# A change to a kernel

A Trainium2 kernel in Tile for eight cores. Each change is traced through the code before it is run; then its result is given, and at the end why.

## The inputs

From the reference program:

~~~python
kernel_name = 'mk_decoder_postln_d1_seqx_r8_621461'
~~~

The reference program's inputs, by name, type and shape, before any split over the cores:

~~~text
x: bfloat16 [128, 64, 128]
ctx_1024: bfloat16 [128, 64, 128]
L0_attn_Wq: bfloat16 [128, 128]
L0_attn_Wk: bfloat16 [128, 128]
L0_attn_Wv: bfloat16 [128, 128]
L0_attn_Wo: bfloat16 [128, 128]
L0_attn_bo: bfloat16 [128]
L0_ffn_gate: bfloat16 [128, 8]
L0_ffn_experts_w1: bfloat16 [8, 128, 512]
L0_ffn_experts_w2: bfloat16 [8, 512, 128]
L0_ffn_experts_w3: bfloat16 [8, 128, 512]
~~~

## The kernel

This version passes the check below.

~~~python
import math
import numpy as np
import ml_dtypes
import concourse.bass as bass
from concourse import mybir
from concourse.libnrt import PhysicalAddress, get_dma_mask_from_physical, logical_to_physical_core_id
F32 = mybir.dt.float32
F16 = mybir.dt.float16
BF16 = mybir.dt.bfloat16
ACT = mybir.ActivationFunctionType
ALU = mybir.AluOpType
AX = mybir.AxisListType
def input_shard_spec():
    s = ("core_a", "core_b", "hbm")
    return {"x": (s, None, None), "ctx_1024": (s, None, None)}
def V(ap, dims, off=0):
    return bass.AP(ap.tensor, ap.offset + off, [list(ap.ap[0])] + [list(d) for d in dims])
def _tables():
    d, half, S, H = 8, 4, 64, 16
    base = (np.arange(0, d, 2) + 0.4 * d) / (1.4 * d)
    pos = np.arange(S)
    sc = base[None] ** (pos / 512.0)[:, None]
    inv = 1 / 10000.0 ** (np.arange(half) / half)
    sn = pos[:, None] * inv[None]
    g = 1 - np.exp(np.linspace(math.log(1 / 32), math.log(1 / 512), H))
    def tab(s, sign):
        sin = np.repeat(np.sin(sn) * s, 2, -1)
        cos = np.repeat(np.cos(sn) * s, 2, -1)
        gp = g[None, :] ** (sign * pos[:, None])
        c = gp[:, :, None] * cos[:, None, :]
        s_ = gp[:, :, None] * sin[:, None, :]
        s_[:, :, 0::2] *= -1
        return c.reshape(S, 128), s_.reshape(S, 128)
    cq, sq = tab(sc, 1)
    ck, sk = tab(1 / sc, -1)
    t = np.concatenate([cq, sq, ck, sk], 1)
    return np.concatenate([t, t], 0).astype(np.float32)
def _consts():
    p = np.arange(128)
    e8 = np.arange(8)
    maskq = ((p[:, None] % 64) // 8 == e8).astype(np.float32)
    maskv = (p[:, None] // 16 == e8).astype(np.float32)
    tabs = _tables()
    f32k = tabs[:, 256:512]
    lt = np.repeat(128.0 * (e8[None] < e8[:, None]), 3, 1)
    off = 896 - 128.0 * e8
    route = np.concatenate(
        [[128.5, 256.5, 384.5], np.concatenate([lt, off[:, None]], 1).reshape(-1), (off[None] + 128.0 * e8[:7, None]).reshape(-1)]
    )
    f32 = np.concatenate(
        [maskq, maskv, np.tile(e8, (128, 1)), np.eye(128), tabs[:, 0:256], np.tile(route, (128, 1))], 1
    ).astype(np.float32)
    q = np.arange(128)
    tril = ((p[:, None] // 64 == q // 64) & (p[:, None] % 64 <= q % 64)).astype(np.float32)
    c = np.arange(128)
    sel = [
        p[:, None] % 64 == n3 * 32 + (2 * hi + c // 64) * 8 + (c % 64) // 8 for n3 in range(2) for hi in range(2)
    ]
    f16 = np.concatenate([np.eye(128), -np.eye(128), tril, maskv], 1).astype(np.float16)
    sel = np.concatenate(sel, 1).astype(np.float16)
    before = p[:, None] < c
    tok = p[:, None] + 128 * np.arange(4)
    tok = tok % 4 * 128 + tok // 4
    disp = np.concatenate([before, np.tile(np.arange(512), (128, 1)), np.repeat(tok, 2, 1), np.tile(np.tile(e8, 4), (128, 1))], 1).astype(np.float16)
    b16 = np.concatenate([np.eye(128), np.eye(128) - 1.0 / 128.0], 1).astype(ml_dtypes.bfloat16)
    return f32k, f32, f16, sel, b16, disp
def kernel(tc, ins, outs):
    nc = tc.nc
    x, ctx, out = ins["x"], ins["ctx_1024"], outs[0]
    dk, d32, d16, dsel, db16, ddisp = (nc.inline_tensor(c, name=f"const{i}") for i, c in enumerate(_consts()))
    ISQ = 1.0 / math.sqrt(8.0)
    with tc.tile_pool(name="sb", bufs=1) as sb, tc.tile_pool(name="wk", bufs=3) as wk, tc.tile_pool(
        name="hp", bufs=4
    ) as hp, tc.tile_pool(name="yp", bufs=6) as yp, tc.tile_pool(
        name="pb", bufs=1, space=bass.MemoryType.PSUM
    ) as pb:
        turn = [0, 5]
        def bank(dt=F32, n=512, k=None):
            if k is None:
                k = turn[0] % turn[1]
                turn[0] += 1
            return pb.tile([128, n], dt, tag=f"b{k}", name=f"b{k}")
        zz = sb.tile([128, 512], BF16, name="zz")
        nc.vector.memset(zz[:], 0.0)
        xs = sb.tile([128, 8, 128], BF16, name="xs")
        cs = sb.tile([128, 8, 128], BF16, name="cs")
        tk = sb.tile([128, 256], F32, name="tk")
        k32 = sb.tile([128, 667], F32, name="k32")
        k16 = sb.tile([128, 392], F16, name="k16")
        ksel = sb.tile([128, 4, 128], F16, name="ksel")
        kb = sb.tile([128, 256], BF16, name="kb")
        wq = sb.tile([128, 4, 128], BF16, name="wq")
        bo = sb.tile([128, 1], BF16, name="bo")
        gate = sb.tile([128, 8], BF16, name="gate")
        wall = sb.tile([128, 8, 1536], BF16, name="wall")
        kd = sb.tile([128, 680], F16, name="kd")
        nc.sync.dma_start(out=xs[:], in_=x[:, :, :].rearrange("b s d -> (b s) d").rearrange("(p k) d -> p k d", k=8))
        nc.scalar.dma_start(out=kb[:], in_=db16[:])
        nc.sync.dma_start(out=wq[:, 0, :], in_=ins["L0_attn_Wq"][:, :])
        nc.scalar.dma_start(out=wq[:, 1, :], in_=ins["L0_attn_Wk"][:, :])
        nc.sync.dma_start(out=wq[:, 2, :], in_=ins["L0_attn_Wv"][:, :])
        nc.scalar.dma_start(out=k16[:], in_=d16[:])
        nc.sync.dma_start(out=tk[:], in_=dk[:])
        nc.gpsimd.dma_start(out=cs[:], in_=ctx[:, :, :].rearrange("(j a) s d -> (a s) j d", a=2))
        nc.sync.dma_start(out=k32[:], in_=d32[:])
        nc.sync.dma_start(out=wq[:, 3, :], in_=ins["L0_attn_Wo"][:, :])
        nc.sync.dma_start(out=bo[:], in_=ins["L0_attn_bo"][:].unsqueeze(1))
        nc.sync.dma_start(out=ksel[:], in_=dsel[:].rearrange("p (a b) -> p a b", a=4))
        nc.sync.dma_start(out=gate[:], in_=ins["L0_ffn_gate"][:, :])
        nc.sync.dma_start(out=wall[:, :, 0:512], in_=ins["L0_ffn_experts_w1"][:, :, :].rearrange("e h i -> h e i"))
        nc.sync.dma_start(out=wall[:, :, 512:1024], in_=ins["L0_ffn_experts_w3"][:, :, :].rearrange("e h i -> h e i"))
        for e in range(8):
            nc.sync.dma_start(
                out=wall[:, e, 1024:1536].rearrange("p (c h) -> p c h", c=4),
                in_=ins["L0_ffn_experts_w2"][e].rearrange("(c p) h -> p c h", p=128),
            )
        nc.sync.dma_start(out=kd[:], in_=ddisp[:])
        slots = tc.dram_tile([1920, 130], F16, name="slots")
        nc.sync.dma_start(
            out=slots[:, :].rearrange("(p k) c -> p k c", k=15), in_=V(zz[:].bitcast(F16), [[0, 15], [1, 130]])
        )
        before, iota512, tok = kd[:, 0:128], kd[:, 128:640], kd[:, 640:648]
        e32 = kd[:, 648:680]
        thr, lt128, end8 = k32[:, 408:411], k32[:, 411:611], k32[:, 611:667]
        ident, cent = kb[:, 0:128], kb[:, 128:256]
        id16, neg16, tril, maskv16 = k16[:, 0:128], k16[:, 128:256], k16[:, 256:384], k16[:, 384:392]
        maskq, maskv, iota8, id32 = k32[:, 0:8], k32[:, 8:16], k32[:, 16:24], k32[:, 24:152]
        tabs = [k32[:, 152:280], k32[:, 280:408], tk[:, 0:128], tk[:, 128:256]]
        def xpos(eng, src, c, s, dst2, j0, n, nm):
            t1 = sb.tile([128, n, 128], F32, name=nm + "1")
            t2 = sb.tile([128, n, 128], F32, name=nm + "2")
            eng.tensor_tensor(t1[:], V(src, [[128, n], [1, 128]]), V(c, [[0, n], [1, 128]]), ALU.mult)
            for o in range(2):
                eng.tensor_tensor(
                    V(t2[:], [[128, n], [2, 64]], o), V(src, [[128, n], [2, 64]], 1 - o), V(s, [[0, n], [2, 64]], o), ALU.mult
                )
            d0 = V(dst2[:], [[16, 16 * n], [1, 8]], 256 * j0)
            eng.tensor_tensor(d0, V(t1[:], [[8, 16 * n], [1, 8]]), V(t2[:], [[8, 16 * n], [1, 8]]), ALU.add)
            eng.tensor_copy(V(dst2[:], [[16, 16 * n], [1, 8]], 256 * j0 + 8), d0)
        def stats(aps, mv):
            st = wk.tile([128, 4, 6], F32, name="st")
            for i, ap in enumerate(aps):
                nc.vector.bn_stats(st[:, i], ap)
            for i in range(len(aps)):
                nc.vector.bn_aggr(mv[:, 2 * i : 2 * i + 2], st[:, i])
        def rstd(mv, n):
            rs = wk.tile([128, 8], F32, name="rs")
            nc.gpsimd.tensor_scalar(rs[:, 0:n], V(mv, [[2, n]], 1), 1e-5, None, ALU.add)
            nc.gpsimd.tensor_tensor(rs[:, 0:n], rs[:, 0:n], mhalf[:, 0:n], ALU.pow)
            return rs
        kp = sb.tile([128, 64, 32], F16, name="kp")
        xT = sb.tile([128, 1024], BF16, name="xT")
        wT = sb.tile([128, 384], BF16, name="wT")
        woC = sb.tile([128, 128], F16, name="woC")
        qk = sb.tile([128, 32, 8, 8], F16, name="qk")
        vs = sb.tile([128, 8, 8, 16], F16, name="vs")
        qT = sb.tile([128, 64, 16], F16, name="qT")
        qbd = sb.tile([128, 64, 8, 16], F16, name="qbd")
        vT = sb.tile([128, 128, 8], F16, name="vT")
        vbd = sb.tile([128, 128, 8, 8], F16, name="vbd")
        P = sb.tile([128, 8, 2, 8, 16], F16, name="P")
        m = sb.tile([128, 128], F16, name="m")
        PT = sb.tile([128, 16, 128], F16, name="PT")
        r16 = sb.tile([128, 128], F16, name="r16")
        rT = sb.tile([128, 128], F16, name="rT")
        O = sb.tile([128, 8, 2, 16, 4], F16, name="O")
        k2 = sb.tile([128, 8, 16, 16], F16, name="k2")
        q2 = sb.tile([128, 8, 16, 16], F16, name="q2")
        W = sb.tile([128, 8, 1024], F16, name="W")
        U = sb.tile([128, 8, 1024], F16, name="U")
        mhalf = sb.tile([128, 8], F32, name="mhalf")
        ss = sb.tile([128, 8], F32, name="ss")
        eps = sb.tile([128, 1], F32, name="eps")
        sq = sb.tile([128, 128], BF16, name="sq")
        x2 = sb.tile([128, 8, 128], F32, name="x2")
        x2T = sb.tile([128, 1024], F16, name="x2T")
        x2L = sb.tile([128, 1024], F16, name="x2L")
        tw = sb.tile([128, 4, 8], F32, name="tw")
        xrow = sb.tile([128, 4, 2, 130], F16, name="xrow")
        ones = sb.tile([128, 128], F16, name="ones")
        ohs = sb.tile([128, 4, 8], F16, name="ohs")
        slot = sb.tile([128, 2, 4], mybir.dt.int32, name="slot")
        edi = sb.tile([128, 8], mybir.dt.int32, name="edi")
        tokw = sb.tile([128, 15, 2], F32, name="tokw")
        def make_w(eng, j):
            eng.tensor_tensor(
                V(W[:], [[128, 8], [8, 16], [1, 8]], 1024 * j), V(k2[:], [[1, 8], [16, 16], [1, 8]], 256 * j),
                V(cs[:], [[0, 8], [8, 16], [1, 8]], 128 * j), ALU.mult,
            )
        def make_u(j, ks=None):
            for b in range(2):
                t = bank(k=ks and ks[b])
                nc.tensor.matmul(t[:], tril, W[:, j, 512 * b : 512 * b + 512], start=True, stop=True)
                nc.scalar.copy(U[:, j, 512 * b : 512 * b + 512], t[:])
        def warm(n):
            t = bank(k=7)
            for _ in range(n):
                nc.tensor.matmul(t[:], zz[:, 0:128], zz[:], start=True, stop=True)
        with tc.manual_schedule():
            nc.vector.memset(kp[:], 0.0)
            nc.gpsimd.memset(mhalf[:], -0.5)
            nc.gpsimd.memset(ones[:], 1.0)
            nc.gpsimd.memset(eps[:], 1e-5)
            warm(7)
            for g in range(2):
                t = bank(BF16, 1024)
                for k in range(4):
                    nc.tensor.transpose(t[:, 128 * k : 128 * k + 128], xs[:, 4 * g + k, :], ident)
                cp = nc.scalar.copy if g else nc.vector.tensor_copy
                cp(V(xT[:], [[8, 128], [1, 4]], 4 * g), V(t[:], [[1, 128], [128, 4]]))
            t = bank(BF16, 1024)
            for i in range(2):
                nc.tensor.transpose(t[:, 128 * i : 128 * i + 128], wq[:, i, :], ident)
            nc.vector.tensor_copy(wT[:, 0:256], t[:, 0:256])
            for j in range(0, 8, 2):
                t = bank()
                for i in range(2):
                    nc.tensor.matmul(
                        t[:, 256 * i : 256 * i + 256], xT[:, 128 * (j + i) : 128 * (j + i) + 128], wT[:, 0:256],
                        start=True, stop=True,
                    )
                cp = nc.vector.tensor_copy if j % 4 else nc.scalar.copy
                cp(V(qk[:], [[8, 2], [64, 32], [1, 8]], 8 * j), V(t[:], [[256, 2], [8, 32], [1, 8]]))
            t = bank(BF16, 1024)
            nc.tensor.transpose(t[:, 0:128], wq[:, 2, :], ident)
            nc.scalar.copy(V(wT[:, 256:384], [[16, 8], [1, 16]]), V(t[:, 0:128], [[1, 8], [8, 16]]))
            tq, tk_ = bank(F16, 1024), bank(F16, 1024)
            for w, t in enumerate((tq, tk_)):
                for h in range(16):
                    for a in range(2):
                        src = V(qk[64 * a : 64 * a + 64], [[1, 64]], 1024 * w + 64 * h)
                        nc.tensor.transpose(
                            t[64 * a : 64 * a + 64, 64 * h : 64 * h + 64], src, id16[64 * a : 64 * a + 64, 64 * a : 64 * a + 64]
                        )
            tv = [bank(), bank()]
            for u in range(8):
                nc.tensor.matmul(
                    tv[u // 4][:, 128 * (u % 4) : 128 * (u % 4) + 128], V(xT[:], [[8, 128]], u), wT[:, 256:384], start=True, stop=True
                )
            nc.vector.tensor_copy(qT[:], V(tq[:], [[1, 64], [64, 16]]))
            for a in range(2):
                nc.scalar.copy(kp[64 * a : 64 * a + 64, :, 16 * a : 16 * a + 16], V(tk_[64 * a : 64 * a + 64], [[1, 64], [64, 16]]))
            for i in range(2):
                nc.scalar.copy(V(vs[:], [[16, 4], [128, 8], [1, 16]], 64 * i), V(tv[i][:], [[128, 4], [16, 8], [1, 16]]))
            for j in range(8):
                nc.vector.tensor_scalar(qbd[:, :, j, :], qT[:], maskq[:, j : j + 1], None, ALU.mult)
            ya = [bank(k=5), bank(k=6)]
            for b in range(2):
                nc.tensor.matmul(ya[b][:], V(bo[:], [[0, 128]]), V(cent, [[0, 4], [1, 128]]), start=True, stop=False, skip_group_check=True)
                for jj in range(4):
                    j = 4 * b + jj
                    nc.tensor.matmul(
                        ya[b][:, 128 * jj : 128 * jj + 128], xT[:, 128 * j : 128 * j + 128], cent, start=False, stop=False, skip_group_check=True
                    )
            warm(4)
            t = bank()
            nc.tensor.matmul(t[:, 0:128], wq[:, 3, :], cent, start=True, stop=True)
            tvt = bank(F16, 1024)
            for d in range(8):
                nc.tensor.transpose(tvt[:, 128 * d : 128 * d + 128], V(vs[:], [[1, 128]], 128 * d), id16)
            nc.scalar.copy(vT[:], V(tvt[:], [[1, 128], [128, 8]]))
            nc.scalar.copy(woC[:], t[:, 0:128])
            warm(2)
            for g in range(4):
                xpos(nc.gpsimd, cs[:, 2 * g : 2 * g + 2], tabs[2], tabs[3], k2, 2 * g, 2, f"kk{g}")
            for j in range(3):
                make_w(nc.gpsimd, j)
            sc = [bank() for _ in range(4)]
            for b in range(4):
                for s in range(16):
                    nc.tensor.matmul(
                        V(sc[b][:], [[128, 2], [1, 16]], (s // 8) * 256 + (s % 8) * 16),
                        qbd[:, 16 * b + s].rearrange("p a b -> p (a b)"), kp[:, 16 * b + s, :],
                        start=(s == 0), stop=False, skip_group_check=True,
                    )
            def vb(eng, u, hf=None):
                o, i = vbd[:, :, u, :], vT[:]
                if hf is not None:
                    o, i = V(vbd[:], [[512, 16], [64, 4], [1, 8]], 256 * hf + 8 * u), V(vT[:], [[64, 16], [8, 4], [1, 8]], 32 * hf)
                if eng is nc.scalar:
                    eng.activation(o, i, ACT.Copy, scale=maskv[:, u : u + 1])
                else:
                    eng.tensor_scalar(o, i, maskv[:, u : u + 1], None, ALU.mult)
            vb(nc.scalar, 0)
            for b in range(4):
                mb = m[:, 32 * b : 32 * b + 32]
                nc.vector.tensor_reduce(mb, V(sc[b][:], [[16, 32], [1, 16]]), AX.X, ALU.max)
                nc.tensor.matmul(sc[b][:], neg16, V(mb, [[1, 32], [0, 16]]), start=False, stop=True, skip_group_check=True)
                nc.scalar.activation(V(P[:], [[1, 512]], 512 * b), sc[b][:], ACT.Exp, scale=ISQ)
            for u in range(1, 8):
                vb(nc.vector, u, 0)
            for u in range(1, 4):
                vb(nc.vector, u, 1)
            for hf in range(2):
                t = bank(F16, 1024)
                for n3 in range(2):
                    for k in range(4):
                        src = V(P[:], [[1, 128]], 128 * n3 + 256 * (4 * hf + k))
                        nc.tensor.transpose(t[:, 128 * (4 * n3 + k) : 128 * (4 * n3 + k) + 128], src, id16)
                nc.scalar.copy(V(PT[:], [[1024, 2], [1, 512]], 512 * hf), V(t[:], [[512, 2], [1, 512]]))
            def pv_part(hf, pv, ks):
                for k in ks:
                    for n3 in range(2):
                        for j in range(8):
                            c = (n3 * 2 + k // 2) * 128 + j * 16
                            nc.tensor.matmul(
                                pv[64 * (k % 2) : 64 * (k % 2) + 64, c : c + 16],
                                vbd[:, j * 16 + n3 * 8 + 4 * hf + k].rearrange("p a b -> p (a b)"),
                                PT[:, n3 * 8 + 4 * hf + k, 16 * j : 16 * j + 16],
                                start=True, stop=True, skip_group_check=True,
                            )
            def spread(hf):
                rb = bank(k=7 * hf)
                for q in range(4):
                    nc.tensor.matmul(
                        rb[:, 128 * q : 128 * q + 128], ksel[64 * hf : 64 * hf + 64, q, :], rT[64 * hf : 64 * hf + 64],
                        start=True, stop=True,
                    )
                rs_ = wk.tile([128, 512], F16, name="rb")
                nc.scalar.copy(rs_[:], rb[:])
                return rs_
            def omult(hf, pv, rs_):
                for n3 in range(2):
                    nc.vector.tensor_tensor(
                        V(O[:], [[1, 2], [128, 8], [4, 16]], n3 * 64 + 2 * hf), V(pv[:], [[128, 2], [16, 8], [1, 16]], 256 * n3),
                        V(rs_[:], [[128, 2], [16, 8], [1, 16]], 256 * n3), ALU.mult,
                    )
            sm, tr = bank(k=1), bank(F16, 1024, k=2)
            def sums(hf):
                for n3 in range(2):
                    for k in range(4):
                        nc.tensor.matmul(
                            sm[:, 64 * hf + 32 * n3 + 8 * k : 64 * hf + 32 * n3 + 8 * k + 8], PT[:, 8 * n3 + 4 * hf + k, :],
                            maskv16, start=True, stop=True, skip_group_check=True,
                        )
                with nc.allow_low_precision(reason="softmax normaliser in fp16 like its numerators"):
                    nc.vector.reciprocal(r16[:, 64 * hf : 64 * hf + 64], sm[:, 64 * hf : 64 * hf + 64])
            def turned(hf):
                h_ = slice(64 * hf, 64 * hf + 64)
                nc.tensor.transpose(tr[h_, 0:128], r16[:, h_], id16)
                nc.vector.tensor_copy(rT[h_], tr[h_, 0:128])
            pv0, pv1 = bank(k=3), bank(k=4)
            warm(2)
            sums(0)
            pv_part(0, pv0, (0, 1))
            for u in range(4, 8):
                vb(nc.vector, u, 1)
            turned(0)
            sums(1)
            pv_part(0, pv0, (2, 3))
            nc.scalar.activation(sq[0:1, 0:1], r16[0:1, 0:1], ACT.Silu)
            rb0 = spread(0)
            turned(1)
            make_w(nc.vector, 4)
            pv_part(1, pv1, (0, 1))
            rb1 = spread(1)
            pv_part(1, pv1, (2, 3))
            make_w(nc.vector, 5)
            omult(0, pv0, rb0)
            omult(1, pv1, rb1)
            make_w(nc.vector, 6)
            make_u(0, (1, 7))
            for b in range(2):
                for jj in range(4):
                    nc.tensor.matmul(
                        ya[b][:, 128 * jj : 128 * jj + 128], O[:, 4 * b + jj].rearrange("p a b c -> p (a b c)"), woC[:],
                        start=False, stop=True, skip_group_check=True,
                    )
            def squares(b):
                for jj in range(4):
                    src = yb if b else ya[b]
                    nc.scalar.activation(
                        sq[:], src[:, 128 * jj : 128 * jj + 128], ACT.Square, accum_out=ss[:, 4 * b + jj : 4 * b + jj + 1]
                    )
            def z_tile(j):
                nc.vector.tensor_tensor(
                    V(qbd[:], [[128, 8], [8, 16], [1, 8]], 1024 * j), V(q2[:], [[1, 8], [16, 16], [1, 8]], 256 * j),
                    V(U[:], [[128, 8], [8, 16], [1, 8]], 1024 * j), ALU.mult,
                )
            def z_sum(j):
                for s in range(8):
                    nc.tensor.matmul(
                        ya[j // 4][:, 128 * (j % 4) : 128 * (j % 4) + 128], id16, V(qbd[:], [[1, 128]], 1024 * j + 128 * s),
                        start=False, stop=(s == 7), skip_group_check=True,
                    )
            mvs = [sb.tile([128, 8], F32, name=f"mvs{b}") for b in range(2)]
            def st_half(b):
                stats([ya[b][:, 128 * jj : 128 * jj + 128] for jj in range(4)], mvs[b])
            rss = [None, None]
            def ln2(b):
                mv = mvs[b]
                rs = wk.tile([128, 4], F32, name="rs2")
                nc.gpsimd.tensor_scalar(rs[:], ss[:, 4 * b : 4 * b + 4], 1e-5 / 128, 1e-10, ALU.mult, ALU.add)
                nc.gpsimd.tensor_tensor(rs[:], rs[:], V(mv[:], [[2, 4]], 1), ALU.add)
                nc.gpsimd.tensor_tensor(rs[:], rs[:], mhalf[:, 0:4], ALU.pow)
                rss[b] = rs
            def ln2b(b):
                mv, rs = mvs[b], rss[b]
                if b:
                    nm = wk.tile([128, 4], F32, name="nm2")
                    nc.vector.scalar_tensor_tensor(nm[:], V(mv[:], [[2, 4]]), -1.0, rs[:], ALU.mult, ALU.mult)
                for jj in range(4):
                    xo, xi = x2[:, 4 * b + jj], ya[b][:, 128 * jj : 128 * jj + 128]
                    if b:
                        nc.scalar.activation(xo, xi, ACT.Identity, bias=nm[:, jj : jj + 1], scale=rs[:, jj : jj + 1])
                    else:
                        nc.vector.tensor_scalar(xo, xi, mv[:, 2 * jj : 2 * jj + 1], rs[:, jj : jj + 1], ALU.subtract, ALU.mult)
            def spread_x(b):
                t = bank()
                for jj in range(4):
                    nc.tensor.matmul(
                        t[:, 128 * jj : 128 * jj + 128], x2[:, 4 * b + jj, :], id32, start=(jj == 0), stop=False, is_transpose=True,
                        skip_group_check=True,
                    )
                nc.scalar.copy(x2T[:, 512 * b : 512 * b + 512], t[:])
                return t
            def low(b, t):
                hi, lo = x2T[:, 512 * b : 512 * b + 512], x2L[:, 512 * b : 512 * b + 512]
                nc.tensor.matmul(t[:], neg16, hi, start=False, stop=True, skip_group_check=True)
                nc.scalar.copy(lo, t[:])
            def logits(b):
                lg = bank(k=7)
                for jj in range(4):
                    j = 4 * b + jj
                    for i, xx in enumerate((x2T, x2L)):
                        nc.tensor.matmul(
                            lg[:, 8 * jj : 8 * jj + 8], xx[:, 128 * j : 128 * j + 128], gate[:], start=(i == 0), stop=(i == 1)
                        )
                return lg
            oh0, oh1 = (sb.tile([128, 4, 4, 8], F32, name=f"oh{b}") for b in range(2))
            def pick(b, lg):
                L = lg[:, 0:32].rearrange("p (a b) -> p a b", a=4)
                mx = wk.tile([128, 4, 8], F32, name="mx")
                ix = wk.tile([128, 4, 8], mybir.dt.uint32, name="ix")
                for jj in range(4):
                    nc.vector.max(mx[:, jj, :], L[:, jj])
                th = wk.tile([128, 4], F32, name="th")
                nc.vector.tensor_tensor(th[:], V(mx[:], [[8, 4]]), V(mx[:], [[8, 4]], 1), ALU.subtract)
                nc.scalar.activation(th[:], th[:], ACT.Tanh, scale=0.5)
                for jj in range(4):
                    nc.vector.max_index(ix[:, jj, :], mx[:, jj, :], L[:, jj])
                return th, ix, (oh0, oh1)[b]
            def pick2(b, st):
                th, ix, oh = st
                nc.vector.tensor_tensor(
                    V(oh[:], [[32, 2], [8, 4], [1, 8]]), V(iota8, [[0, 2], [0, 4], [1, 8]]), V(ix[:], [[1, 2], [8, 4], [0, 8]]), ALU.is_equal
                )
                (nc.vector if b else nc.gpsimd).tensor_tensor(oh[:, 2] if b == 0 else ohs[:], oh[:, 0], oh[:, 1], ALU.add)
                if b == 0:
                    nc.gpsimd.tensor_tensor(oh[:, 3], oh[:, 0], oh[:, 1], ALU.subtract)
                    nc.gpsimd.tensor_tensor(oh[:, 3], oh[:, 3], V(th[:], [[1, 4], [0, 8]]), ALU.mult)
                    nc.gpsimd.tensor_tensor(oh[:, 3], oh[:, 3], oh[:, 2], ALU.add)
                    nc.gpsimd.tensor_scalar(tw[:], oh[:, 3], 0.5, None, ALU.mult)
                else:
                    for k in range(2):
                        nc.gpsimd.tensor_scalar(
                            V(xrow[:], [[260, 4]], 130 * k + 129), th[:], 0.5 - k, 0.5, ALU.mult, ALU.add
                        )
            yb = sb.tile([128, 512], F32, name="yb")
            nc.scalar.copy(yb[:], ya[1][:])
            for h in range(2):
                xpos(nc.gpsimd, yb[:, 256 * h : 256 * h + 256], tabs[0], tabs[1], q2, 4 + 2 * h, 2, f"qq{1 + h}")
            xpos(nc.vector, ya[0][:], tabs[0], tabs[1], q2, 0, 4, "qq0")
            make_u(1)
            make_u(2)
            squares(0)
            make_w(nc.vector, 3)
            make_u(3)
            make_u(4)
            z_tile(0)
            z_sum(0)
            make_w(nc.vector, 7)
            make_u(5)
            z_tile(1)
            z_sum(1)
            z_tile(2)
            z_sum(2)
            z_tile(3)
            z_sum(3)
            make_u(6)
            z_tile(4)
            make_u(7)
            z_sum(4)
            st_half(0)
            ln2(0)
            squares(1)
            z_tile(5)
            z_sum(5)
            z_tile(6)
            z_sum(6)
            warm(3)
            ln2b(0)
            t0 = spread_x(0)
            z_tile(7)
            z_sum(7)
        PC = [(0, 1), (2, 3), (4, 5), (6, 7)]
        every = [sb.tile([128, 8, len(js), 128], BF16, name=f"every{i}") for i, js in enumerate(PC)]
        ov = out[:, :, :].rearrange("(r j a) s d -> (a s) r j d", a=2, j=8)
        with tc.collective(replica_groups=[list(range(8))], shared_outs=[t[:] for t in every], sems=len(PC)) as cc:
            def gate_up(wt, xin, nch, xup, pool=False):
                gt, u = bank(), bank()
                n = len(nch)
                N = 512 // n
                for t, o in ((gt, 0), (u, 512)):
                    for k, c in enumerate(nch):
                        nc.tensor.matmul(
                            t[:, N * k : N * k + N], wt[:, o + 128 * c : o + 128 * c + 128], xup if o else xin, start=True, stop=True
                        )
                sg = wk.tile([128, 512], F16, name="sg")
                nc.scalar.activation(sg[:], gt[:], ACT.Silu)
                h = hp.tile([128, 512], F16, name="h")
                if pool:
                    us = V(qk[:], [[1, 512]])
                    nc.scalar.copy(us, u[:])
                    return h, lambda: nc.gpsimd.tensor_tensor(h[:], us, sg[:], ALU.mult)
                return h, lambda: nc.vector.tensor_tensor(h[:], u[:], sg[:], ALU.mult)
            def dense(g):
                js = PC[g]
                nt = len(js)
                N, ne = 128 * nt, 4 // nt
                t0 = 128 * js[0]
                acc = bank(k=6) if g else sb.tile([128, N], F32, name=f"acc{g}")
                ys = {}
                def item(e, c0):
                    hb = []
                    cs_ = list(range(c0, c0 + ne))
                    def A():
                        h, mul = gate_up(wall[:, e], x2T[:, t0 : t0 + N], cs_, xes[e // 2][:, e % 2] if g else x2T[:, t0 : t0 + N], (g, e, c0) in ((0, 4, 0), (1, 6, 0)))
                        hb.append(h)
                        return mul
                    def B():
                        h = hb[0]
                        if c0 == 0 and not g:
                            ys[e] = bank(k=5 + e % 2)
                        y = acc if g else ys[e]
                        if g and e == 0 and c0 == 0:
                            for jj in range(nt):
                                nc.tensor.matmul(
                                    y[:, 128 * jj : 128 * jj + 128], V(x2T[:], [[2, 128]], t0 + jj), id16,
                                    start=(jj == 0), stop=False, skip_group_check=True,
                                )
                        for jj in range(nt):
                            for k, c in enumerate(cs_):
                                nc.tensor.matmul(
                                    y[:, 128 * jj : 128 * jj + 128],
                                    V(h[:], [[2, 128]], N * k + jj) if g else h[:, N * k + 128 * jj : N * k + 128 * jj + 128],
                                    wall[:, e, 1024 + 128 * c : 1152 + 128 * c],
                                    start=(not g and jj == 0 and c == 0), stop=(c == 3 and (e == 7 or not g)), skip_group_check=True,
                                )
                        if c0 + ne == 4 and not g:
                            return W
                    def W():
                            y = ys[e]
                            yw = yp.tile([128, 256], F32, name="yw")
                            for jj in range(nt):
                                nc.scalar.activation(
                                    yw[:, 128 * jj : 128 * jj + 128], y[:, 128 * jj : 128 * jj + 128], ACT.Copy,
                                    scale=tw[:, js[jj], e : e + 1],
                                )
                            nc.gpsimd.tensor_tensor(
                                acc[:], acc[:] if e else x2[:, js[0] : js[0] + nt].rearrange("p a b -> p (a b)"), yw[:, 0:N], ALU.add
                            )
                    return A, B, None
                return [item(e, c0) for e in range(8) for c0 in range(0, 4, ne)], acc
            wb = PT[:].rearrange("p a b -> p (a b)").rearrange("p (a b) -> p a b", a=8)
            wT8 = sb.tile([8, 256], F16, name="wT8")
            wd = tc.dram_tile([8, 256], F16, name="wd")
            def spread_w():
                t = bank()
                for jj in range(2):
                    nc.tensor.transpose(t[0:8, 128 * jj : 128 * jj + 128], tw[:, 2 + jj], id32)
                nc.scalar.copy(wT8[:], t[0:8, 0:256])
                nc.sync.dma_start(out=wd[:, :], in_=wT8[:])
                nc.sync.dma_start(out=wb, in_=bass.AP(wd[:, :].tensor, wd[:, :].offset, [[0, 128], [256, 8], [1, 256]]))
            xes = {}
            def weigh(q):
                xe = yp.tile([128, 2, 256], F16, name="xe", bufs=2)
                nc.vector.tensor_tensor(xe[:], V(x2T[:], [[0, 2], [1, 256]], 256), wb[:, 2 * q : 2 * q + 2], ALU.mult)
                xes[q] = xe
            def ranks():
                rk = bank(k=7)
                oh = ohs[:].rearrange("p a b -> p (a b)")
                nc.tensor.matmul(rk[:, 0:32], before, oh, start=True, stop=False, skip_group_check=True)
                for j in range(4):
                    nc.tensor.matmul(rk[:, 32:40], ones[:], ohs[:, j], start=False, stop=(j == 3), skip_group_check=True)
                nc.tensor.matmul(rk[:, 40:72], before, oh, start=False, stop=False, skip_group_check=True)
                nc.tensor.matmul(rk[:, 40:72], ones[:], e32, start=False, stop=False, skip_group_check=True)
                for j in range(3):
                    for o in (0, 40):
                        nc.tensor.matmul(
                            rk[:, o + 8 * j + 8 : o + 32], ones[:], V(ohs[:], [[0, 3 - j], [1, 8]], 8 * j),
                            start=False, stop=(j == 2), skip_group_check=True,
                        )
                return rk
            o8, ge, pk, nd3 = (sb.tile([128, n], F32, name=nm) for n, nm in ((8, "o8"), (32, "ge"), (64, "pk"), (24, "nd3")))
            pr = sb.tile([128, 200], F32, name="pr")
            def slots1(rk):
                vec = nc.vector
                vec.tensor_tensor(V(nd3[:], [[3, 8], [1, 3]]), V(rk[:], [[1, 8], [0, 3]], 32), V(thr, [[0, 8], [1, 3]]), ALU.is_gt)
                vec.tensor_tensor(V(pr[:], [[25, 8], [1, 24]]), V(nd3[:], [[0, 8], [1, 24]]), V(lt128, [[25, 8], [1, 24]]), ALU.mult)
                vec.tensor_reduce(o8[:], V(pr[:], [[25, 8], [1, 25]]), AX.X, ALU.add)
            def slots2(rk):
                vec = nc.vector
                vec.scalar_tensor_tensor(
                    V(ge[:], [[8, 4], [1, 8]]), V(rk[:], [[8, 4], [1, 8]]), 127.5, V(o8[:], [[0, 4], [1, 8]]), ALU.is_gt, ALU.mult
                )
                vec.tensor_tensor(ge[:], ge[:], rk[:, 40:72], ALU.add)
                vec.tensor_tensor(V(pk[:], [[32, 2], [1, 32]]), V(oh1[:], [[32, 2], [1, 32]]), V(ge[:], [[0, 2], [1, 32]]), ALU.mult)
                with nc.allow_low_precision(reason="small whole numbers"):
                    vec.tensor_reduce(slot[:].rearrange("p a b -> p (a b)"), V(pk[:], [[8, 8], [1, 8]]), AX.X, ALU.add)
            def owners():
                vec = nc.vector
                ed, en = sb.tile([128, 56], F32, name="ed"), sb.tile([128, 8], F32, name="en")
                vec.tensor_reduce(en[:], V(nd3[:], [[3, 8], [1, 3]]), AX.X, ALU.add)
                vec.scalar_tensor_tensor(en[:], en[:], 128.0, o8[:], ALU.mult, ALU.add)
                vec.tensor_tensor(V(ed[:], [[8, 7], [1, 8]]), V(en[:], [[0, 7], [1, 8]]), V(end8, [[8, 7], [1, 8]]), ALU.is_le)
                vec.tensor_reduce(en[:, 0:7], V(ed[:], [[8, 7], [1, 8]]), AX.X, ALU.add)
                vec.tensor_scalar(edi[:, 0:7], en[:, 0:7], 7.0, None, ALU.min)
            sent = []
            def scatter(js):
                for j in js:
                    for k in range(2):
                        i = nc.gpsimd.indirect_dma_start(
                            slots[:, :], bass.IndirectOffsetOnAxis(ap=slot[:, k, j : j + 1], axis=0), xrow[:, j, k, :], None
                        )
                        for o in sent:
                            tc.declare_no_dep(i.ins, o.ins, reason="scatters to distinct slots")
                        sent.append(i)
            stg = [(W if d < 5 else U)[:].rearrange("p a b -> p (a b)")[:, 1536 * (d % 5) : 1536 * (d % 5) + 1536].bitcast(BF16) for d in range(7)]
            vf = vbd[:].rearrange("p a b c -> p (a b c)")
            srow = vf[:, 0:1950]
            xg = vf[:, 1950 : 1950 + 1920]
            cb = [vf[:, 4096 + 512 * i : 4608 + 512 * i] for i in range(8)]
            def fetch():
                for d in range(7):
                    r = nc.sync.value_load(edi[0:1, d : d + 1], min_val=0, max_val=7)
                    nc.sync.dma_start(out=stg[d], in_=wall[:, bass.ds(r, 1), :].rearrange("p a b -> p (a b)"))
            def gather(k):
                a, b = ((0, 4), (4, 8), (8, 15))[k]
                i = nc.sync.dma_start(
                    out=srow[:, 130 * a : 130 * b].rearrange("p (t c) -> p t c", c=130),
                    in_=slots[128 * a : 128 * b, :].rearrange("(t p) c -> p t c", p=128),
                )
                for o in sent:
                    tc.add_manual_dep(
                        i.ins, o.ins.name, mybir.DependencyInfo(mybir.DependencyClass.Sync, mybir.DependencyReason.DATA),
                        reason="every scatter may fill these slots",
                    )
            def spin(k):
                a, b = ((0, 4), (4, 8), (8, 15))[k]
                nc.gpsimd.tensor_copy(tokw[:, a:b], V(srow, [[130, b - a], [1, 2]], 130 * a + 128))
                t = bank(F16, 1024, k=7)
                for i in range(a, b):
                    nc.tensor.transpose(t[:, 128 * (i - a) : 128 * (i - a) + 128], srow[:, 130 * i : 130 * i + 128], id16)
                nc.scalar.copy(xg[:, 128 * a : 128 * b], t[:, 0 : 128 * (b - a)])
            def sparse(g):
                yb_ = []
                acc = []
                def item(i):
                    hb = []
                    wt = wall[:, i] if i < 8 else stg[i - 8]
                    ci = cb[i % 8]
                    def A():
                        h, mul = gate_up(wt, xg[:, 128 * i : 128 * i + 128], range(4), xg[:, 128 * i : 128 * i + 128])
                        hb.append(h)
                        nc.vector.tensor_scalar(ci, iota512, tokw[:, i, 0:1], tokw[:, i, 1:2], ALU.is_equal, ALU.mult)
                        return mul
                    def B():
                        y = bank(k=5)
                        for c in range(4):
                            nc.tensor.matmul(
                                y[:, 0:128], hb[0][:, 128 * c : 128 * c + 128], wt[:, 1024 + 128 * c : 1152 + 128 * c],
                                start=(c == 0), stop=(c == 3),
                            )
                        ys = yp.tile([128, 128], F16, name="ys")
                        nc.scalar.copy(ys[:], y[:, 0:128])
                        hb.append(ys)
                    def C():
                        if i == 0:
                            acc.append(bank(k=7))
                            for jj in range(4):
                                nc.tensor.matmul(
                                    acc[0][:, 128 * jj : 128 * jj + 128], V(x2T[:], [[4, 128]], 512 + jj), id16,
                                    start=(jj == 0), stop=False, skip_group_check=True,
                                )
                        for jj in range(4):
                            nc.tensor.matmul(
                                acc[0][:, 128 * jj : 128 * jj + 128], ci[:, 128 * jj : 128 * jj + 128], hb[1][:],
                                start=False, stop=(i == 14), skip_group_check=True,
                            )
                    return A, B, C
                return [item(i) for i in range(15)], acc
            def ln3(g, y):
                n = len(PC[g])
                mv = sb.tile([128, 8], F32, name=f"mvo{g}")
                box = []
                def st_():
                    stats([y[:, 128 * jj : 128 * jj + 128] for jj in range(n)], mv)
                def rs_():
                    if g == 1:
                        rs = wk.tile([128, 2], F32, name="rs3")
                        nc.scalar.activation(rs[:], V(mv[:], [[2, n]], 1), ACT.Sqrt, bias=eps[:])
                        nc.vector.reciprocal(rs[:], rs[:])
                    else:
                        rs = rstd(mv[:, 0 : 2 * n], n)
                    box.append(rs)
                def ap_(jj):
                    src = y[:, 128 * jj : 128 * jj + 128]
                    nc.vector.tensor_scalar(
                        every[g][:, 0, jj], src, mv[:, 2 * jj : 2 * jj + 1], box[0][:, jj : jj + 1], ALU.subtract, ALU.mult
                    )
                return [st_, rs_, lambda: ap_(0), lambda: ap_(1), lambda: send(g)]
            def send(g):
                js = PC[g]
                for arm in tc.SwitchCoreId([mybir.EngineType.Pool, mybir.EngineType.SP], n=256):
                    rank = arm.logical % 8
                    base = arm.logical - rank
                    phys = [logical_to_physical_core_id(base + r, arm.node_id_4) for r in range(8)]
                    dst = PhysicalAddress.from_phys(phys[0], node_id=arm.node_id_4)
                    if rank:
                        cc.remote_dma(
                            every[g][:, rank], every[g][:, 0], remote_sem=cc.sems[g], pid=dst.pnc, routing_id=dst.rid,
                            dma_engine_mask=get_dma_mask_from_physical(phys[rank], phys[0]),
                        )
                    else:
                        n = sum(get_dma_mask_from_physical(phys[r], phys[0]).bit_count() for r in range(1, 8))
                        cc.wait_entry_barrier(synchronizes=[every[g][:]])
                        cc.wait_inc(cc.sems[g], n, acquire=[every[g][:, 1:8]])
                        if g == 1:
                            od = out[:, :, :].rearrange("b s d -> (b s) d").rearrange("(r g p k) d -> g p r (k d)", r=8, g=4, p=128)
                            nc.sync.dma_start(out=od[1], in_=every[g][:].rearrange("p r k d -> p r (k d)"))
                        elif g > 1:
                            od = out[:, :, :].rearrange("b s d -> (b s) d").rearrange(
                                "(r h p e k) d -> h e p r (k d)", r=8, h=2, p=128, e=2
                            )
                            nc.sync.dma_start(out=od[1][g - 2], in_=every[g][:].rearrange("p r k d -> p r (k d)"))
                        else:
                            for jj, j in enumerate(js):
                                nc.sync.dma_start(out=ov[:, :, j], in_=every[g][:, :, jj])
            with tc.manual_schedule():
                side, after = [], {}
                def early():
                    low(0, t0)
                    st_half(1)
                    ln2(1)
                def rows():
                    nc.gpsimd.tensor_copy(V(pr[:], [[25, 8]], 24), V(lt128, [[25, 8]], 24))
                    nc.gpsimd.tensor_copy(V(xrow[:], [[130, 8]], 128), tok)
                    for k in range(2):
                        nc.gpsimd.tensor_copy(xrow[:, :, k, 0:128], x2[:, 4:8])
                box = {}
                def put(k, f, *a):
                    def run():
                        box[k] = f(*[box.get(v, v) if isinstance(v, str) else v for v in a])
                    return run
                after[0] = [early]
                after[1] = [put("lg", logits, 0)]
                after[2] = [lambda: ln2b(1)]
                after[3] = [put("p", pick, 0, "lg")]
                after[4] = [put("t", spread_x, 1), put("_", pick2, 0, "p")]
                after[5] = [put("_", low, 1, "t"), rows]
                after[6] = [put("lg", logits, 1), put("p", pick, 1, "lg"), put("_", pick2, 1, "p"), spread_w]
                after[8] = [put("rk", ranks)]
                after[9] = [put("_", slots1, "rk"), put("_", slots2, "rk"), lambda: scatter((0, 1, 2, 3))]
                after[14] = [owners]
                after[17] = [lambda: gather(0), lambda: gather(1), lambda: gather(2), fetch]
                parts = [dense(0), dense(1), sparse(2)]
                n1 = 10
                first = 16 + n1
                seq = parts[0][0] + parts[1][0][:n1] + parts[2][0] + parts[1][0][n1:]
                for q in range(4):
                    i = 4 * q + 16
                    after.setdefault((i if i < first else i + 15) - 3, []).append(lambda q=q: weigh(q))
                for k in range(3):
                    after.setdefault(first - 2 + k, []).append(lambda k=k: spin(k))
                i = first + 2
                for f in ln3(0, parts[0][1]):
                    after.setdefault(i, []).append(f)
                    i += 1
                mv4 = sb.tile([128, 8], F32, name="mv4")
                def norms():
                    acc = parts[2][1][0]
                    stats([acc[:, 128 * jj : 128 * jj + 128] for jj in range(4)], mv4)
                    return rstd(mv4, 4)
                def shift(rs):
                    nm = wk.tile([128, 4], F32, name="nm3")
                    nc.vector.scalar_tensor_tensor(nm[:], V(mv4[:], [[2, 4]]), -1.0, rs[:, 0:4], ALU.mult, ALU.mult)
                    return nm
                def finish(k, rs, nm):
                    acc = parts[2][1][0]
                    for jj in (2 * k, 2 * k + 1):
                        nc.scalar.activation(
                            every[2 + k][:, 0, jj % 2], acc[:, 128 * jj : 128 * jj + 128], ACT.Identity,
                            bias=nm[:, jj : jj + 1], scale=rs[:, jj : jj + 1],
                        )
                    send(2 + k)
                after.setdefault(first + 18, []).append(put("rs", norms))
                after.setdefault(first + 20, []).append(put("nm", shift, "rs"))
                after[first + 20].append(put("_", finish, 0, "rs", "nm"))
                late = {first + 20: put("_", finish, 1, "rs", "nm")}
                pb_, pc_, pw_ = [], [], []
                for i, (A, B, C) in enumerate(seq):
                    mul = A()
                    for f in after.get(i, ()):
                        f()
                    mul()
                    if i in late:
                        late[i]()
                    pb_.append((B, C))
                    if len(pb_) > 2:
                        b_, c_ = pb_.pop(0)
                        w_ = b_()
                        if w_:
                            pw_.append(w_)
                        if c_:
                            pc_.append(c_)
                    if pw_ and i > 4:
                        pw_.pop(0)()
                    if len(pc_) > 1 or i == first + 17:
                        pc_.pop(0)()
                for b_, c_ in pb_:
                    b_()
                nc.scalar.activation(sq[0:1, 0:1], eps[0:1], ACT.Sqrt)
                for f in ln3(1, parts[1][1]):
                    f()
~~~

## The check

Each version is built for the chip and then run in the instruction-level simulator with its race detector on. The run must end, and the outputs must be finite and agree with the reference within bounds. A version can fail by a data race, a semaphore race, a deadlock, NaN or inf, wrong values, a read of memory that it has not written, or a refusal by the build. The simulator fills memory that was never written with NaN and refuses most reads of bytes that still belong to an earlier tile. Tile gives a tile its slot at its first write; tiles of one tag take their slots in the order in which the code first writes them, while other ready work may be reordered; a deadlock over slots is found when the kernel is built.

## Change 1, to the kernel above

~~~diff
--- before.py
+++ after.py
@@ -520,7 +520,9 @@
                 N, ne = 128 * nt, 4 // nt
                 t0 = 128 * js[0]
                 acc = bank(k=6) if g else sb.tile([128, N], F32, name=f"acc{g}")
-                ys = {}
+                ys, yws = {}, []
+                DV = (3, 6)
+                accd = yb[:, 0:256]
                 def item(e, c0):
                     hb = []
                     cs_ = list(range(c0, c0 + ne))
@@ -551,15 +553,27 @@
                             return W
                     def W():
                             y = ys[e]
+                            base = x2[:, js[0] : js[0] + nt].rearrange("p a b -> p (a b)")
+                            if e in DV:
+                                for jj in range(nt):
+                                    r = slice(128 * jj, 128 * jj + 128)
+                                    nc.vector.scalar_tensor_tensor(
+                                        accd[:, r], y[:, r], tw[:, js[jj], e : e + 1], base[:, r] if e == DV[0] else accd[:, r],
+                                        ALU.mult, ALU.add,
+                                    )
+                                if e == DV[-1]:
+                                    nc.gpsimd.tensor_tensor(acc[:], acc[:], accd[:], ALU.add)
+                                return
                             yw = yp.tile([128, 256], F32, name="yw")
                             for jj in range(nt):
                                 nc.scalar.activation(
                                     yw[:, 128 * jj : 128 * jj + 128], y[:, 128 * jj : 128 * jj + 128], ACT.Copy,
                                     scale=tw[:, js[jj], e : e + 1],
                                 )
-                            nc.gpsimd.tensor_tensor(
-                                acc[:], acc[:] if e else x2[:, js[0] : js[0] + nt].rearrange("p a b -> p (a b)"), yw[:, 0:N], ALU.add
-                            )
+                            if e == 0:
+                                yws.append(yw)
+                            else:
+                                nc.gpsimd.tensor_tensor(acc[:], acc[:] if not yws else yws.pop()[:, 0:N], yw[:, 0:N], ALU.add)
                     return A, B, None
                 return [item(e, c0) for e in range(8) for c0 in range(0, 4, ne)], acc
             wb = PT[:].rearrange("p a b -> p (a b)").rearrange("p (a b) -> p a b", a=8)
~~~

### Trace

1. The diff, in order.
 - Hunk 1a: `ys, yws = {}, []` adds a Python list that holds a `yw` tile back.
 - Hunk 1b: `DV = (3, 6)` names two experts of the dense part.
 - Hunk 1c: `accd = yb[:, 0:256]` reuses half of the fp32 tile `yb` in pool `sb`.
 - Hunk 2a: `base` is `x2[:, js[0] : js[0] + nt]` flattened, [128, 256] for g = 0.
 - Hunk 2b: for e in 3, 6 a VectorE `scalar_tensor_tensor` reads the PSUM bank of `ys[e]`, `tw` and `base` or `accd`, and writes `accd`; at e = 6 GpSimd adds `accd` into `acc`.
 - Hunk 2c: e = 0 no longer writes `acc`; its `yw` is kept, and e = 1 adds the two `yw` tiles into `acc`. No semaphore is written by hand and no bank index changes.

2. Names. Does `yb` inside `dense` mean the fp32 tile? It is assigned in `kernel` by `yb = sb.tile([128, 512], F32, name="yb")`, before `dense` is called. `sparse` binds only `yb_`, and `squares` only reads `yb`. `dense` never assigns it, so the closure finds that tile. `dense(1)` also forms `accd` but returns no `W`, because `if c0 + ne == 4 and not g` is false for g = 1; it never touches it. The inner `W` still shadows the tile `W` only within `item`, and `stg` takes the outer one. `base` in `send` is a separate local. Closed.

3. When each `W` runs. For g = 0, `nt` = 2 and `ne` = 2, so items are (e, 0), (e, 2), sixteen in all. `B` of item i−2 runs in trip i, since `len(pb_) > 2` first holds at i = 2. `W` of e comes from item 2e+1, at trip 2e+3: e = 0 at 3, e = 1 at 5, e = 2 at 7, e = 3 at 9, e = 6 at 15, e = 7 at 17. The pop needs `i > 4`: W0 is popped at 5, W1 at 6, W2 at 7, W3 at 9, W6 at 15, W7 at 17. The queue is first in, first out, so the order is 0 to 7.

4. The sum by hand.
 - e = 0: `yws` = [yw0], no write of `acc`.
 - e = 1: `yws` is not empty, so `acc` = yw0 + yw1; the conditional picks `yws.pop()` and never reads unwritten `acc`.
 - e = 2: `yws` is empty, `acc` += yw2.
 - e = 3: `e == DV[0]`, so `accd` = y3·tw3 + x2, for both 128-column halves.
 - e = 4, 5: `acc` += yw4, yw5.
 - e = 6: `accd` = y6·tw6 + `accd`, then `acc` += `accd`.
 - e = 7: `acc` += yw7.
 The total is x2 plus eight weighted outputs, each once. The operand order (in0·scalar)+in1 follows the use in `ln2b`, `nm[:], V(mv[:], [[2, 4]]), -1.0, rs[:]`. Only fp32 addition order differs; routing does not read `acc`. Closed.

5. Who else uses the bytes of `yb`? They are written by `nc.scalar.copy(yb[:], ya[1][:])`, then read by the two GpSimd `xpos` calls and by `squares(1)` on ScalarE, all issued in the first block. `st_half(1)` and `ln2b(1)` read `ya[1]`, not `yb`. The first `accd` write is in trip 9, so Tile sees a write after reads on one live tile and orders it. No other tile takes the tag `yb` in a pool. No reader of the old contents follows. Closed.

6. Are the `base` bytes ready and still intact at e = 3? `x2[:, 0:2]` is written by `ln2b(0)` in the first block through `nc.vector.tensor_scalar(xo, xi, ...)`. `ln2b(1)` writes x2[:, 4:8] only. Nothing overwrites blocks 0 and 1 later, so deferring the read from e = 0 to e = 3 is harmless.

7. Is the new instruction legal? in0 is `y[:, r]`, 128 fp32 columns of one PSUM bank; in1 is SBUF fp32; the scalar is a [128, 1] fp32 slice of `tw`; the output is SBUF fp32. The Trainium skill's PSUM page allows a VectorE instruction one tensor input from PSUM, and here there is exactly one. All operands start at partition 0, so the two-quadrant hang does not arise. For e = 6, output and in1 are the same elements in the same order, with a two-source op that has no 2-port split. GpSimd's new add takes `acc` and `accd`, both SBUF. Closed.

8. Read after write on VectorE: e = 6 reads what e = 3 wrote. The VectorE page warns that the DRAIN does not protect this; Tile records accesses through the tile `yb` and emits the wait, and other VectorE work lies between anyway. GpSimd's read of `accd` after the e = 6 writes is a tracked cross-engine dependency.

9. PSUM banks. y3 sits in bank 6 and y6 in bank 5, by `bank(k=5 + e % 2)`. Bank 6 after y3 is first written by e = 5 in item 10, trip 12, after W3 in trip 9. Bank 5 after y6 is next the `bank(k=5)` of `sparse`, whose first item is 26 (16 + 10), so its `B` runs in trip 28. The tile release waits for all accessors, now VectorE instead of ScalarE, so PE cannot write under the VectorE read.

10. Could that make a cycle? In trip 9 VectorE runs `slots1`, `slots2`, the `mul` of item 9, then the two e = 3 instructions. They wait on PE's `B` of item 7, which needs h of item 7, multiplied by VectorE in trip 7. `tw` comes from GpSimd in trip 4 through `pick2(0)`. The e = 6 add on GpSimd waits only for VectorE in trip 15, whose inputs are PE's item 13. GpSimd's pooled `mul` of item 8 (0, 4, 0) in trip 8 precedes all of it. Every wait points backwards in program order. Closed.

11. Slots of `yw`: tag bufs is 6. yw0 stays live until the e = 1 add, so two are live at that time; there are six users instead of eight. Each has a reader and is released. No SBUF is added, since `accd` is a view.

12. Consumers. `ln3(0, parts[0][1])` starts in trip first + 2 = 28 and reads `acc`, finished in trip 17. `spread_w` reads `tw[:, 2 + jj]`, untouched by the change.

13. Weighing: no fault followed from any step. The riskiest new access is the reuse of `yb` as `accd`; it closes on `squares(1)` being its last reader, before trip 9 and tracked on the same tile. The forecast is that the version passes.

Verdict before the run: it passes the check (chance of passing: 95 in 100).

### Result

The version passed the check.

## Why change 1 passed

A near version was refused by the build:

~~~text
ValueError: Not enough space for pool "yp" with 9.5 kb per partition, max_allocated=0 in MemoryType.SB. There was 9 kb per partition left
Pool allocated at kernel.py:92
~~~

From that version to this one:

~~~diff
--- before.py
+++ after.py
@@ -523,5 +523,5 @@
                 ys, yws = {}, []
                 DV = (3, 6)
-                accd = None if g else sb.tile([128, N], F32, name="accd")
+                accd = yb[:, 0:256]
                 def item(e, c0):
                     hb = []
~~~

The change needs a second running sum, `accd`, of 256 fp32 columns: 256 × 4 = 1,024 bytes per partition. The easiest place to break was the space for it. The line that keeps it right is `accd = yb[:, 0:256]`, a view that allocates nothing.

The near version differs only there: `accd = None if g else sb.tile([128, N], F32, name="accd")`. Its build stopped with `Not enough space for pool "yp" with 9.5 kb per partition`, with 9 kb left. The printed tiles give that size: `yw` 6 × 1,024, `xe` 2 × 1,024 and `ys` 6 × 256 bytes make 9,728 bytes, or 9.5 KiB. Dropping the 1 KiB tile leaves about 10 KiB, enough by about 0.5 KiB. The rule comes from the message: every pool must fit in what remains.

The view is sound because the old contents of `yb` are dead. Their last readers are the two `xpos` calls on GpSimd and `squares(1)`, all in the first block, while `accd` is first written by expert 3 in trip 9. Tile orders that write after the reads, since both go through one live tile.

The sum is also whole: `yws` carries expert 0 into expert 1's add, and `base` enters once, at expert 3.

On a chip. No chip run of this version is shown, and a pass in the simulator leaves that open.

The trace in hindsight. The forecast was right. Step 5 decided it, with step 11's "No SBUF is added, since `accd` is a view", which is what the near version's refusal bears out; the trace formed no space total.

Step 10 has one false phrase: the expert 6 add "waits only for VectorE in trip 15". It also reads `acc`, last written by GpSimd's expert 5 add in trip 13. That dependency points backwards too, so the conclusion stands.

The pass settles, for the simulator, the reuse of `yb`, the slots of `yw` and the absence of a cycle.

To carry over. When a change adds an accumulator in a nearly full SBUF, check whether it allocates or views an existing tile; if it views one, find the last reader of the old contents and confirm that the first new write comes after it on the same tracked tile.
